# Attention phase: two of the four value-projection tiles moved into the head loop, with the next batch's load, squares, mean and scaling rescheduled and PSUM banks 6 and 7 reassigned

A Trainium2 kernel in raw Bass, reviewed for correctness before it was run.

## The reference

~~~python
import numpy as np
import jax
import jax.numpy as jnp
def _softmax(x, axis=-1):
    return jax.nn.softmax(x, axis=axis)
def _gelu(x):
    return jax.nn.gelu(x, approximate=True)
def _silu(x):
    return jax.nn.silu(x)
def _sigmoid(x):
    return jax.nn.sigmoid(x)
def _layernorm(x, axis=-1, eps=1e-05):
    m = jnp.mean(x, axis=axis, keepdims=True)
    v = jnp.var(x, axis=axis, keepdims=True)
    return (x - m) / jnp.sqrt(v + eps)
def _scatter_add(tgt, idx, src, axis=0):
    return tgt.at[idx].add(src)
def _segment_sum(src, seg, n):
    return jax.ops.segment_sum(src, seg, n)
kernel_name = 'mk_prb_d1_jaxref_r4_c1c510'
def setup_inputs(seed: int=0):
    np.random.seed(seed)
    _w = jnp.asarray
    def _L0_attn_setup():
        import jax, jax.numpy as jnp
        import numpy as np
        EPS = 1e-12
        def _ln(x, g, b):
            m = x.mean(-1, keepdims=True)
            v = x.var(-1, keepdims=True)
            return (x - m) / jnp.sqrt(v + EPS) * g + b
        def _shift(x):
            return jnp.pad(x[:, :-1], ((0, 0), (1, 0), (0, 0)))
        key = jax.random.key(seed)
        ks = jax.random.split(key, 20)
        B, T, H = (4, 512, 512)
        I = 4 * H
        f32 = jnp.float32
        def gamma(k):
            return 1.0 + 0.1 * jax.random.normal(k, (H,), f32)
        def beta(k):
            return 0.1 * jax.random.normal(k, (H,), f32)
        def w(k, i, o):
            return 0.02 * jax.random.normal(k, (i, o), f32)
        return {'x': jax.random.normal(ks[0], (B, T, H), f32), 'ln1_g': gamma(ks[1]), 'ln1_b': beta(ks[2]), 'ln2_g': gamma(ks[3]), 'ln2_b': beta(ks[4]), 'tm_g': gamma(ks[5]), 'tm_b': beta(ks[6]), 'time_decay': -(0.2 + jax.random.uniform(ks[7], (H,), f32)), 'time_first': jax.random.uniform(ks[8], (H,), f32), 'Wk': w(ks[9], H, H), 'Wv': w(ks[10], H, H), 'Wr': w(ks[11], H, H), 'Wo': w(ks[12], H, H), 'bo': jnp.zeros((H,), f32), 'cm_g': gamma(ks[13]), 'cm_b': beta(ks[14]), 'Wck': w(ks[15], H, I), 'Wcv': w(ks[16], I, H), 'Wcr': w(ks[17], H, H)}
    _L0_attn_in = _L0_attn_setup()
    def _L0_ffn_setup():
        import jax, jax.numpy as jnp
        import numpy as np
        B, S, HID = (2, 512, 512)
        NUM_HEADS = 16
        HEAD_DIM = HID // NUM_HEADS
        NUM_EXPERTS = 8
        TOP_K = 2
        INTER = 1024
        EPS = 1e-05
        def _rmsnorm(x, w, eps=EPS):
            return x * jax.lax.rsqrt(jnp.mean(x * x, axis=-1, keepdims=True) + eps) * w
        def _moe(x_flat, Wr, Wg, Wu, Wd):
            T = x_flat.shape[0]
            logits = x_flat @ Wr.T
            top_logits, top_idx = jax.lax.top_k(logits, TOP_K)
            probs = jax.nn.softmax(top_logits, axis=-1)
            cw = jnp.zeros((T, NUM_EXPERTS), x_flat.dtype)
            cw = cw.at[jnp.arange(T)[:, None], top_idx].add(probs)
            hg = jnp.einsum('eih,th->eti', Wg, x_flat)
            hu = jnp.einsum('eih,th->eti', Wu, x_flat)
            y = jnp.einsum('ehi,eti->eth', Wd, jax.nn.silu(hg) * hu)
            return jnp.einsum('eth,te->th', y, cw)
        key = jax.random.key(seed)
        ks = jax.random.split(key, 12)
        sd_h = 1.0 / np.sqrt(HID)
        sd_i = 1.0 / np.sqrt(INTER)
        return {'x': jax.random.normal(ks[0], (B, S, HID), jnp.float32), 'Wq': jax.random.normal(ks[1], (HID, HID), jnp.float32) * sd_h, 'Wk': jax.random.normal(ks[2], (HID, HID), jnp.float32) * sd_h, 'Wv': jax.random.normal(ks[3], (HID, HID), jnp.float32) * sd_h, 'Wo': jax.random.normal(ks[4], (HID, HID), jnp.float32) * sd_h, 'w_ln1': jnp.ones((HID,), jnp.float32), 'w_ln2': jnp.ones((HID,), jnp.float32), 'Wr': jax.random.normal(ks[5], (NUM_EXPERTS, HID), jnp.float32) * sd_h, 'Wg': jax.random.normal(ks[6], (NUM_EXPERTS, INTER, HID), jnp.float32) * sd_h, 'Wu': jax.random.normal(ks[7], (NUM_EXPERTS, INTER, HID), jnp.float32) * sd_h, 'Wd': jax.random.normal(ks[8], (NUM_EXPERTS, HID, INTER), jnp.float32) * sd_i}
    _L0_ffn_in = _L0_ffn_setup()
    _d = {'L0_attn_x': _L0_attn_in['x'], 'L0_attn_ln1_g': _L0_attn_in['ln1_g'], 'L0_attn_ln1_b': _L0_attn_in['ln1_b'], 'L0_attn_ln2_g': _L0_attn_in['ln2_g'], 'L0_attn_ln2_b': _L0_attn_in['ln2_b'], 'L0_attn_tm_g': _L0_attn_in['tm_g'], 'L0_attn_tm_b': _L0_attn_in['tm_b'], 'L0_attn_time_decay': _L0_attn_in['time_decay'], 'L0_attn_time_first': _L0_attn_in['time_first'], 'L0_attn_Wk': _L0_attn_in['Wk'], 'L0_attn_Wv': _L0_attn_in['Wv'], 'L0_attn_Wr': _L0_attn_in['Wr'], 'L0_attn_Wo': _L0_attn_in['Wo'], 'L0_attn_bo': _L0_attn_in['bo'], 'L0_attn_cm_g': _L0_attn_in['cm_g'], 'L0_attn_cm_b': _L0_attn_in['cm_b'], 'L0_attn_Wck': _L0_attn_in['Wck'], 'L0_attn_Wcv': _L0_attn_in['Wcv'], 'L0_attn_Wcr': _L0_attn_in['Wcr'], 'L0_ffn_Wq': _L0_ffn_in['Wq'], 'L0_ffn_Wk': _L0_ffn_in['Wk'], 'L0_ffn_Wv': _L0_ffn_in['Wv'], 'L0_ffn_Wo': _L0_ffn_in['Wo'], 'L0_ffn_w_ln1': _L0_ffn_in['w_ln1'], 'L0_ffn_w_ln2': _L0_ffn_in['w_ln2'], 'L0_ffn_Wr': _L0_ffn_in['Wr'], 'L0_ffn_Wg': _L0_ffn_in['Wg'], 'L0_ffn_Wu': _L0_ffn_in['Wu'], 'L0_ffn_Wd': _L0_ffn_in['Wd']}
    _x0 = _d['L0_attn_x']
    _d['L0_attn_x'] = jax.random.normal(jax.random.fold_in(jax.random.key(seed), 1), (4, 512, 512), dtype=_x0.dtype)
    del _x0
    return _d
def reference(L0_attn_x, L0_attn_ln1_g, L0_attn_ln1_b, L0_attn_ln2_g, L0_attn_ln2_b, L0_attn_tm_g, L0_attn_tm_b, L0_attn_time_decay, L0_attn_time_first, L0_attn_Wk, L0_attn_Wv, L0_attn_Wr, L0_attn_Wo, L0_attn_bo, L0_attn_cm_g, L0_attn_cm_b, L0_attn_Wck, L0_attn_Wcv, L0_attn_Wcr, L0_ffn_Wq, L0_ffn_Wk, L0_ffn_Wv, L0_ffn_Wo, L0_ffn_w_ln1, L0_ffn_w_ln2, L0_ffn_Wr, L0_ffn_Wg, L0_ffn_Wu, L0_ffn_Wd):
    def _L0_attn_ref(x, ln1_g, ln1_b, ln2_g, ln2_b, tm_g, tm_b, time_decay, time_first, Wk, Wv, Wr, Wo, bo, cm_g, cm_b, Wck, Wcv, Wcr):
        import jax, jax.numpy as jnp
        import numpy as np
        EPS = 1e-12
        def _ln(x, g, b):
            m = x.mean(-1, keepdims=True)
            v = x.var(-1, keepdims=True)
            return (x - m) / jnp.sqrt(v + EPS) * g + b
        def _shift(x):
            return jnp.pad(x[:, :-1], ((0, 0), (1, 0), (0, 0)))
        B, T, H = x.shape
        x1 = _ln(x, ln1_g, ln1_b)
        xln = _ln(x1, tm_g, tm_b)
        xs = _shift(xln)
        mix = xln * time_first + xs * (1.0 - time_first)
        v = xln @ Wv
        r = jax.nn.sigmoid(mix @ Wr)
        dec = jnp.exp(time_decay[None, :] * (T - 1 - jnp.arange(T))[:, None])
        vmix = jnp.einsum('bth,th->bh', v, dec)[:, None, :]
        time_out = r * (vmix @ Wo + bo)
        x2 = x + time_out
        xc = _ln(_ln(x2, ln2_g, ln2_b), cm_g, cm_b)
        xcs = _shift(xc)
        kc = jnp.square(jax.nn.relu(xcs @ Wck))
        vc = kc @ Wcv
        rc = jax.nn.sigmoid(xc @ Wcr)
        return x2 + rc * vc
    def _L0_ffn_ref(x, Wq, Wk, Wv, Wo, w_ln1, w_ln2, Wr, Wg, Wu, Wd):
        import jax, jax.numpy as jnp
        import numpy as np
        B, S, HID = (2, 512, 512)
        NUM_HEADS = 16
        HEAD_DIM = HID // NUM_HEADS
        NUM_EXPERTS = 8
        TOP_K = 2
        INTER = 1024
        EPS = 1e-05
        def _rmsnorm(x, w, eps=EPS):
            return x * jax.lax.rsqrt(jnp.mean(x * x, axis=-1, keepdims=True) + eps) * w
        def _moe(x_flat, Wr, Wg, Wu, Wd):
            T = x_flat.shape[0]
            logits = x_flat @ Wr.T
            top_logits, top_idx = jax.lax.top_k(logits, TOP_K)
            probs = jax.nn.softmax(top_logits, axis=-1)
            cw = jnp.zeros((T, NUM_EXPERTS), x_flat.dtype)
            cw = cw.at[jnp.arange(T)[:, None], top_idx].add(probs)
            hg = jnp.einsum('eih,th->eti', Wg, x_flat)
            hu = jnp.einsum('eih,th->eti', Wu, x_flat)
            y = jnp.einsum('ehi,eti->eth', Wd, jax.nn.silu(hg) * hu)
            return jnp.einsum('eth,te->th', y, cw)
        b, s, hid = x.shape
        residual = x
        xn = _rmsnorm(x, w_ln1)
        q = (xn @ Wq.T).reshape(b, s, NUM_HEADS, HEAD_DIM)
        k = (xn @ Wk.T).reshape(b, s, NUM_HEADS, HEAD_DIM)
        v = (xn @ Wv.T).reshape(b, s, NUM_HEADS, HEAD_DIM)
        scale = 1.0 / np.sqrt(HEAD_DIM)
        attn = jnp.einsum('bqhd,bkhd->bhqk', q, k) * scale
        causal = jnp.tril(jnp.ones((s, s), bool))
        attn = jnp.where(causal[None, None], attn, -jnp.inf)
        attn = jax.nn.softmax(attn, axis=-1)
        h = jnp.einsum('bhqk,bkhd->bqhd', attn, v).reshape(b, s, hid)
        x = residual + h @ Wo.T
        residual = x
        xn = _rmsnorm(x, w_ln2)
        moe_out = _moe(xn.reshape(-1, hid), Wr, Wg, Wu, Wd).reshape(b, s, hid)
        return residual + moe_out
    x = L0_attn_x
    xn = _layernorm(x, axis=-1)
    x = x + _L0_attn_ref(xn, L0_attn_ln1_g, L0_attn_ln1_b, L0_attn_ln2_g, L0_attn_ln2_b, L0_attn_tm_g, L0_attn_tm_b, L0_attn_time_decay, L0_attn_time_first, L0_attn_Wk, L0_attn_Wv, L0_attn_Wr, L0_attn_Wo, L0_attn_bo, L0_attn_cm_g, L0_attn_cm_b, L0_attn_Wck, L0_attn_Wcv, L0_attn_Wcr) + _L0_ffn_ref(xn, L0_ffn_Wq, L0_ffn_Wk, L0_ffn_Wv, L0_ffn_Wo, L0_ffn_w_ln1, L0_ffn_w_ln2, L0_ffn_Wr, L0_ffn_Wg, L0_ffn_Wu, L0_ffn_Wd)
    return x
_drawn_inputs = setup_inputs
def setup_inputs(seed=0):
    import zlib
    import numpy as np
    out = dict(_drawn_inputs(seed))
    spreads = {'L0_attn_bo': (0.0, 0.494), 'L0_ffn_w_ln1': (1.0, 0.6), 'L0_ffn_w_ln2': (1.0, 0.6)}
    factors = {'L0_attn_ln1_g': 8.0,
     'L0_attn_ln1_b': 6.775,
     'L0_attn_ln2_g': 8.0,
     'L0_attn_ln2_b': 8.0,
     'L0_attn_tm_g': 8.0,
     'L0_attn_tm_b': 5.715,
     'L0_attn_time_decay': 4.97,
     'L0_attn_time_first': 8.0,
     'L0_attn_Wr': 6.826,
     'L0_attn_cm_g': 8.0,
     'L0_attn_cm_b': 8.0,
     'L0_attn_Wcr': 6.846}
    for name, (base, spread) in spreads.items():
        noise = np.random.default_rng([zlib.crc32(name.encode()), seed]).standard_normal(out[name].shape)
        drawn = base * np.exp(spread * noise) if base else spread * noise
        out[name] = jnp.asarray(drawn.astype(out[name].dtype))
    for name, factor in factors.items():
        out[name] = (out[name] * factor).astype(out[name].dtype)
    return out
~~~

## The kernel before

This version passed the check below.

Parts that the change does not touch are left out, as marked.

~~~python
from contextlib import ExitStack
import concourse.bass as bass
from concourse import mybir
F32 = mybir.dt.float32
F32R = mybir.dt.float32r
BF16 = mybir.dt.bfloat16
ALU = mybir.AluOpType
ACT = mybir.ActivationFunctionType
AX = mybir.AxisListType
P = 128
B, S, H = 4, 512, 512
TT = S // P
HC = H // P
HEADS, HD = 16, 32
E = 8
I_CM = 2048
I_MOE = 1024
CH = 256
CK = CH // P
CHUNKS_CM = I_CM // CH
CHUNKS_E = I_MOE // CH
T_ALL = B * TT
TILE = 256
TP = TILE // P
TILES = (2 * B * S - E) // TILE + E
MAX_TILES = B * S // TILE
ROUTE = 2 * TT * E + 2 * TT
NEG = -1.0e30
LN_EPS = 1e-5
LN12_EPS = 1e-12
RMS_EPS = 1e-5
QK_SCALE = HD ** -0.5
V_TMG, V_TMB, V_TF, V_TD, V_CMG, V_CMB, V_W1, V_W2 = range(8)
R_G1, R_B1, R_G2, R_B2 = range(4)
def mm3(pe, out, w_hi, w_lo, x_hi, x_lo, first, last):
    pe.matmul(out, lhsT=w_hi, rhs=x_hi, start=first, stop=False)
    pe.matmul(out, lhsT=w_hi, rhs=x_lo, start=False, stop=False)
    return pe.matmul(out, lhsT=w_lo, rhs=x_hi, start=False, stop=last)
def time_mix_phase(nc, psum, ident, d):
    ZERO_PARTS = 32
    ZEROS = TILES * TILE * H // (B * ZERO_PARTS * P)
    assert ZEROS * B * ZERO_PARTS * P == TILES * TILE * H
    MOMENTS, AFFINE = 2 * TT + 2, 2 * TT
    STATS_A = 3 * MOMENTS + AFFINE
    STATS_C = 2 * MOMENTS + AFFINE
    with ExitStack() as ctx:
        def sb(name, shape, dt=F32):
            return ctx.enter_context(nc.sbuf_tensor("tm_" + name, shape, dt))
        def sem(name):
            return ctx.enter_context(nc.semaphore("tm_" + name))
        with ExitStack() as shared:
            w_stage = shared.enter_context(nc.sbuf_tensor("tm_w_stage", [P, 3, HC * H], F32))
# ... lines 53 to 79 left out
        A, C = 0, 1
# ... lines 81 to 120 left out
        N_CONST = 7
        CONSTS = HC + 3
        R = TT + 1
# ... lines 124 to 126 left out
        def _(sp):
            def load_x(b):
                sp.dma_start(x_in[:, :, :], d["x"][b].rearrange(tokens, p=P)).then_inc(x_loaded, 16)
            def xn_rows_out(b):
                sp.wait_ge(xn_ready, b * TT + TT)
                sp.dma_start(d["xn"][b].rearrange(tokens, p=P), xn[:, :, :]).then_inc(xn_out, 16)
            def xc_halves_out(b):
                sp.wait_ge(xc_hi_ready, b * HC + HC)
                sp.dma_start(d["xc_hi"][b], xc_hi[:, :, :].bitcast(F32)).then_inc(xc_out, 16)
                sp.wait_ge(xc_lo_ready, b * HC + HC)
                sp.dma_start(d["xc_lo"][b], xc_lo[:, :, :].bitcast(F32)).then_inc(xc_out, 16)
            def sequence(b, before, more, more2):
                sp.wait_ge(xn_out, b * 16 + 16)
                sp.dma_start(xn_res[:, :, :], d["xn"][b].rearrange(tokens, p=P)).then_inc(res_loaded, 16)
                if more:
                    xn_rows_out(b + 1)
# ... lines 143 to 175 left out
        def _(pool):
# ... lines 177 to 180 left out
            def inverse_root(chain, at):
                pool.wait_ge(stat[chain], at + 2 * TT + 1)
                pool.tensor_tensor(rstd[:, chain, :], var_eps[:, chain, :], minus_half[:, :],
                                   ALU.pow).then_inc(rstd_ready[chain], 1)
            def low(dst, src, hi, hi_ready, first, step, ready):
                for c in range(HC):
                    pool.wait_ge(hi_ready, first + step * (c + 1))
                    pool.tensor_tensor(dst[:, c, :], src(c), hi[:, c, :].bitcast(F32), ALU.subtract).then_inc(ready, 1)
            def low_x(b):
                low(x_lo, lambda c: xT[:, c, 1:S + 1], x_hi, x_split, b * 2 * HC, 2, x_lo_ready)
            def low_mix(b):
                low(m_lo, lambda c: mix[:, c, :], m_hi, m_hi_ready, b * HC, 1, m_lo_ready)
            def low_xc(b, xcT):
                low(xc_lo, lambda c: xcT[:, c, :], xc_hi, xc_hi_ready, b * HC, 1, xc_lo_ready)
            def sequence(b, before, more):
                if before:
                    inverse_root(C, (b - 1) * STATS_C)
# ... lines 198 to 222 left out
        def _(act):
            def normed(dst, src, chain, at, ready):
                act.wait_ge(stat[chain], at + MOMENTS)
                for j in range(TT):
# ... lines 227 to 259 left out
            def gate_rc(b, rc):
# ... lines 261 to 264 left out
                act.dma_start(d["rc"][b].rearrange(tokens, p=P), rc[:, :, :]).then_inc(rc_out, 16)
            def sequence(b, before, more):
                if more:
                    norm_x(b + 1)
# ... lines 269 to 301 left out
        def _(dve):
            def moments(chain, src, at, eps):
                for j in range(TT):
                    dve.bn_stats(stats[:, chain, j, :], src[:, j, :]).then_inc(stat[chain], 1)
                dve.wait_ge(stat[chain], at + TT)
                dve.memset(spare[:, 4:5], 0.0)
# ... lines 308 to 311 left out
            def scales(chain, at, turn):
# ... lines 313 to 315 left out
                dve.wait_ge(stat[chain], at + MOMENTS)
            def affine_norm(chain, dst, src, row_g, row_b, at):
                for j in range(TT):
                    dve.scalar_tensor_tensor(dst[:, j, :], src[:, j, :], mv[:, chain, j, 0:1], rows[:, row_g, :],
# ... lines 320 to 353 left out
            def time_sums(b, before):
                for m in range(HC):
                    dve.wait_ge(v_done, b * HC + m + 1)
                    if m:
                        dve.wait_ge(vmix_step, b * (HC + 1) + m)
# ... lines 359 to 365 left out
            def residual(b):
# ... lines 367 to 374 left out
                dve.wait_ge(x2_step, b * 2 * TT + 2 * TT)
            def sequence(b, before, more, more2):
                if more:
                    scales(A, (b + 1) * STATS_A, (b + 1) * 3)
# ... lines 379 to 420 left out
        def _(pe):
            def turn(src, bank, done):
                for c in range(HC):
                    for j in range(TT):
# ... lines 425 to 429 left out
            def turn_xc(b):
                pe.wait_ge(norm_ready[C], b * TT + TT)
                turn(t2, HC, xc_turned)
            def by_token(n, hi, lo, done):
                for j in range(TT):
                    for k in range(HC):
# ... lines 436 to 439 left out
            def v(b):
                for m in range(HC):
                    for k in range(HC):
# ... lines 443 to 447 left out
                        last = mm3(pe, psum[m][:, :], w_hi[:, 0, k, cols], w_lo[:, 0, k, cols],
                                   x_hi[:, k, :], x_lo[:, k, :], k == 0, k == HC - 1)
                    last.then_inc(v_done, 1)
            def r(b):
                pe.wait_ge(m_lo_ready, b * HC + HC)
# ... lines 453 to 459 left out
            def rc(b):
                pe.wait_ge(xc_lo_ready, b * HC + HC)
                by_token(2, xc_hi, xc_lo, rc_done)
            def sequence(b, before, more):
                v(b)
                if before:
# ... lines 466 to 487 left out
def channel_mix_phase(nc, psum, d, routing, acc, stage, first_tile):
    WD = HC * CH
    WW = WD + CK * H
    STEPS = 2 * B
    TURNS = CHUNKS_CM // 2
    tokens = "(j p) h -> p j h"
    with ExitStack() as ctx:
        def sb(nm, shape, dt=F32):
            return ctx.enter_context(nc.sbuf_tensor("cm_" + nm, shape, dt))
        def sem(nm):
            return ctx.enter_context(nc.semaphore("cm_" + nm))
# ... lines 499 to 532 left out
        def _(sp):
# ... lines 534 to 537 left out
            for b in range(B):
                sp.dma_start(x_hi[:, :, b, 2:S + 2].bitcast(F32), d["xc_hi"][b]).then_inc(x_loaded[b], 16)
                sp.dma_start(x_lo[:, :, b, 2:S + 2].bitcast(F32), d["xc_lo"][b]).then_inc(x_loaded[b], 16)
                if b == 0:
                    load(1, 1)
# ... lines 543 to 590 left out
        def _(act):
            def split(u, n, g):
                act.wait_ge(stage_in[u], n * 16 + 16)
                if g is not None:
                    act.wait_ge(y_done, g * TT + 2 * TT)
                act.activation(w_hi[:, u, :], stage[:, u, :], ACT.Copy).then_inc(w_hi_ready[u], 1)
            def up(g, s):
                for m in range(CK):
# ... lines 599 to 620 left out
        def _(dve):
            dve.memset(x_hi[:, :, :, 0:2].bitcast(F32), 0.0).then_inc(zeroed, 1)
            dve.memset(x_lo[:, :, :, 0:2].bitcast(F32), 0.0).then_inc(zeroed, 1)
            dve.memset(spare[:, 1:2], 0.0).then_inc(a_full, CK)
            dve.memset(spare[:, 2:3], 0.0).then_inc(y_done, 2 * TT)
# ... lines 626 to 704 left out
class Router:
    MEMBER, SLOTS, DONE = 1, 18 + E, 21 + E
    def __init__(self, nc, ctx, rank_bank, total_bank, routing):
        def sb(nm, shape, dt=F32):
            return ctx.enter_context(nc.sbuf_tensor("rt_" + nm, shape, dt))
        def sem(nm):
            return ctx.enter_context(nc.semaphore("rt_" + nm))
# ... lines 712 to 800 left out
def experts_phase(nc, psum, ident, routing, first_tile, d):
    C = CHUNKS_E
    WU, WD = HC * CH, 2 * HC * CH
    WW = WD + CK * H
    STAGES = C
    G = TILES * C
    TURNS = TILES // 2
# ... lines 808 to 810 left out
    with ExitStack() as ctx:
        def sb(nm, shape, dt=F32):
            return ctx.enter_context(nc.sbuf_tensor("ex_" + nm, shape, dt))
        def sem(nm):
            return ctx.enter_context(nc.semaphore("ex_" + nm))
# ... lines 816 to 847 left out
        UP, DOWN = slice(0, WD), slice(WD, WW)
# ... lines 849 to 891 left out
        def _(act):
            def split_up(g, n, c):
                act.wait_ge(stage_in[c], n * 16 + 16)
                act.activation(w_hi[:, c % 2, UP], stage[c][:, UP], ACT.Copy).then_inc(wu_hi_ready, 1)
            def split_down(g, c):
                act.activation(w_hi[:, c % 2, DOWN], stage[c][:, DOWN], ACT.Copy).then_inc(wd_hi_ready, 1)
            def split_x(n, p):
                act.wait_ge(turned, n + 3)
# ... lines 900 to 943 left out
        def _(dve):
            def low(dst, src, hi):
                return dve.tensor_tensor(dst, src, hi.bitcast(F32), ALU.subtract)
            def split_up(g, c):
                dve.wait_ge(wu_hi_ready, g + 1)
                low(w_lo[:, c % 2, UP], stage[c][:, UP], w_hi[:, c % 2, UP]).then_inc(wu_lo_ready, 1)
            def split_down(g, c):
                dve.wait_ge(wd_hi_ready, g + 1)
                low(w_lo[:, c % 2, DOWN], stage[c][:, DOWN], w_hi[:, c % 2, DOWN]).then_inc(wd_lo_ready, 1)
            def split_x(n, p):
                for k in range(HC):
# ... lines 955 to 1041 left out
def combine_phase(nc, routing, acc, d):
    slots, _, weights = routing
    tokens = "(j p) h -> p j h"
    with ExitStack() as ctx:
        def sb(nm, shape, dt=F32):
            return ctx.enter_context(nc.sbuf_tensor("co_" + nm, shape, dt))
        def sem(nm):
            return ctx.enter_context(nc.semaphore("co_" + nm))
# ... lines 1050 to 1079 left out
                        dve.scalar_tensor_tensor(acc[:, t, :], y[:, t, n, :], weights[:, n, b, j:j + 1], acc[:, t, :],
                                                 ALU.mult, ALU.add).then_inc(added, 1)
def attention_phase(nc, psum, ident, ident_bf, causal, causal_t, d):
    N_W = 3
    LAG = 10
    WO_AT = LAG + 12
    SETS = HEADS // 2
    PAIR = 2 * HD
    PAIRS = HEADS // 2
    def high_by_dve(n):
        return n >= HEADS - LAG
    BY_DVE = [high_by_dve(n) for n in range(HEADS)].count(True)
    def rounded(n, by_dve):
        return [high_by_dve(m) for m in range(n + 1)].count(by_dve)
    V_HI_COLS, V_HI_STEP, V_HI_TILE = 7 * HD, 4 * HD, 3 * HD
    V_LO_COLS, V_LO_STEP, V_LO_TILE = 3 * HD, 2 * HD, HD
    S_AT = {3: (0, 0), 2: (1, 0), 0: (1, 3 * P), 1: (2, 0)}
    PT_AT = {0: (0, 0), 1: (1, 0), 3: (1, 3 * P), 2: (2, 0)}
    PT_PARTS = ((0, 512), (512, 512), (1024, 256))
    PT_COLS = 512 + 512 + 256
    STACK = 3 * HD
# ... lines 1101 to 1103 left out
    with ExitStack() as ctx:
        def sb(name, shape, dt=F32):
            return ctx.enter_context(nc.sbuf_tensor("at_" + name, shape, dt))
        def shared(*tensors):
            with ExitStack() as shared_ctx:
                return [shared_ctx.enter_context(nc.sbuf_tensor("at_" + name, shape, dt)) for name, shape, dt in tensors]
        def sem(name):
            return ctx.enter_context(nc.semaphore("at_" + name))
# ... lines 1112 to 1208 left out
        route_out = sem("route_out")
        pre_out = sem("pre_out")
        tokens = "(j p) h -> p j h"
        block = ctx.enter_context(nc.Block())
        def value_columns(values, step, j, place):
            return values[:, j * PAIRS:(j + 1) * PAIRS, place * step:place * step + HD]
        def value_products(j, place):
            return psum[j][:, :].rearrange("p (pair place n) -> p pair place n", place=2, n=HD)[:, :, place, :]
        @block.sync
        def _(sp):
            def load_x(b):
                sp.dma_start(xn[:, :, :], d["xn"][b].rearrange(tokens, p=P)).then_inc(xn_loaded, 16)
            def stack_halves(dst, halves, loaded):
                for g, half in enumerate(halves):
                    for n in range(4):
                        sp.dma_start(dst[g * HD:(g + 1) * HD, n * HC:(n + 1) * HC, :].bitcast(F32),
                                     half[n * HD:(n + 1) * HD, :, :].bitcast(F32)).then_inc(loaded, 16)
            def stack_q():
                stack_halves(q2, (q_hi, q_hi, q_lo), q2_in)
            def stack_k():
                stack_halves(k2, (k_hi, k_lo, k_hi), k2_in)
                sp.dma_start(k2[STACK:STACK + 1, :, :].bitcast(F32),
                             ones[:, :]).then_inc(k2_in, 16)
            def maxima(b):
                for n in range(2):
                    sp.wait_ge(max_rows_ready, b * 2 + n + 1)
                    sp.dma_start(
                        q2[STACK:STACK + 1, n * SETS:(n + 1) * SETS, :].bitcast(F32),
                        max_rows[:, :].bitcast(F32)).then_inc(max_in, 16)
            def residual(b):
                sp.wait_ge(turned_scores_done, b * HEADS + SETS)
                sp.dma_start(wo, d["w_at"][N_W].rearrange("p (k n) -> p k n", k=HC)).then_inc(wo_in, 16)
                sp.dma_start(xp, d["xn"][b].rearrange(tokens, p=P)).then_inc(res_loaded, 16)
                sp.wait_ge(turned_scores_done, b * HEADS + HEADS)
                sp.dma_start(base, d["x2"][b].rearrange(tokens, p=P)).then_inc(res_loaded, 16)
# ... lines 1244 to 1249 left out
            def route_rows_out(b):
                sp.wait_ge(routes_ready, b + 1)
                sp.dma_start(d["route"][b], routes[:, :]).then_inc(route_out, 16)
            load_x(0)
            sp.dma_start(vecs[:, :, :], d["vecs"]).then_inc(const_in, 16)
            sp.dma_start(wr[:, :, :], d["w_r"]).then_inc(const_in, 16)
# ... lines 1256 to 1258 left out
            sp.wait_ge(consts_ready, 7)
            sp.wait_ge(q_lo_ready, HC)
            stack_q()
            sp.wait_ge(k_lo_ready, HC)
            stack_k()
            with sp.Fori(0, B - 1) as b:
                sp.wait_ge(v_done, b * TT + TT)
                load_x(b + 1)
                maxima(b)
                residual(b)
                rows_out(b)
                sp.wait_ge(q_lo_ready, b * HC + 2 * HC)
                stack_q()
                sp.wait_ge(logits_done, b + 1)
                stack_k()
                route_rows_out(b)
            maxima(B - 1)
            residual(B - 1)
            rows_out(B - 1)
            route_rows_out(B - 1)
            sp.wait_ge(rows_sent, 16 * B)
            sp.wait_ge(pre_out, 16 * B)
            sp.wait_ge(route_out, 16 * (B + 1))
        @block.gpsimd
        def _(pool):
# ... lines 1284 to 1295 left out
            for place in range(2):
                at = 2 * HD + place * V_HI_STEP
                pool.memset(v_hi[:, :, at:at + HD].bitcast(F32), 1.0).then_inc(consts_ready, 1)
            pool.memset(spare[:, 2:3], 0.0).then_inc(route_out, 16)
            def tail(b):
# ... lines 1301 to 1306 left out
            with pool.Fori(0, B - 1) as b:
                inverse_root(0, b + 1)
                tail(b)
            tail(B - 1)
        @block.scalar
        def _(act):
            def squares(n, src, unused, b):
                for j in range(TT):
                    if n:
                        act.wait_ge(xp_ready, b * TT + j + 1)
                    act.activation(unused[:, j, :], src[:, j, :], ACT.Square,
                                   accum_out=sq[:, n, j:j + 1]).then_inc(sq_ready[n], 1)
            def scaled(n, dst, src, b):
                act.wait_ge(rstd_ready[n], b + 1)
                for j in range(TT):
                    act.activation(dst[:, j, :], src[:, j, :], ACT.Copy,
                                   scale=rstd[:, n, j:j + 1]).then_inc(norm_ready[n], 1)
            def high(dst, bank, done, ready, b, gain=None):
                for c in range(HC):
                    act.wait_ge(done, b * HC + c + 1)
                    act.activation(dst[:, c, :], psum[bank + c][:, :], ACT.Copy,
                                   scale=1.0 if gain is None else vecs[:, gain, c:c + 1]).then_inc(ready, 1)
            def high_v(b):
                for j in range(TT):
                    act.wait_ge(v_done, b * TT + j + 1)
                    for place in range(2):
                        act.activation(value_columns(v_hi, V_HI_STEP, j, place), value_products(j, place),
                                       ACT.Copy).then_inc(v_hi_ready, 1)
            def max_row(b, n, bank):
                act.wait_ge(max_turned, b * 2 + n + 1)
                if n:
# ... lines 1338 to 1340 left out
            def exps(b, i):
                act.wait_ge(turned_scores_done, b * HEADS + i + 1)
                if i >= 2:
                    act.wait_ge(p_lo_ready, b * HEADS + i - 1)
                for n, (at, cols) in enumerate(PT_PARTS):
                    act.activation(p_full[i % 2][:, at:at + cols], psum[3 + n][:, 0:cols], ACT.Exp,
                                   scale=QK_SCALE).then_inc(exp_ready, 1)
# ... lines 1348 to 1355 left out
                    act.wait_ge(o_ready, b * HEADS // 2 + n)
                act.activation(sums_rec[0:PAIR, :], psum[6 + n % 2][PAIR:2 * PAIR, :], ACT.Ln).then_inc(rec_ready, 1)
                act.wait_ge(rec_ready, b * HEADS + 2 * n + 1)
                act.activation(sums_rec[0:PAIR, :], sums_rec[0:PAIR, :], ACT.Exp, scale=-1.0).then_inc(rec_ready, 1)
            def heads(b, more):
                for s in range(HEADS + LAG + 2):
                    if s == 4 and more:
                        act.wait_ge(xn_loaded, b * 16 + 32)
                        squares(0, xn, o, b + 1)
                    if s == SETS:
                        max_row(b, 0, 7)
                    if s == LAG - 1 and more:
                        scaled(0, xn, xn, b + 1)
                    if s == HEADS:
                        max_row(b, 1, 0)
                    if LAG <= s < HEADS + LAG:
                        exps(b, s - LAG)
                    if s >= LAG + 3 and (s - LAG) % 2:
                        inverse_sums(b, (s - LAG - 3) // 2)
                    if s == WO_AT:
                        high_wo(b)
# ... lines 1377 to 1394 left out
            act.wait_ge(xn_loaded, 16)
            squares(0, xn, junk1, 0)
            scaled(0, xn, xn, 0)
            def high_w(n):
                if n:
                    act.wait_ge(w_in[n], 16)
                act.activation(w_hi[:, n, :, :].rearrange("p k n -> p (k n)"), w_stage[:, n, :],
                               ACT.Copy).then_inc(w_hi_ready, 1)
            act.wait_ge(const_in, 48)
            high_w(0)
            high(x_hi, 0, x_turned, x_hi_ready, 0, V_W1)
            for n in range(1, N_W):
                high_w(n)
            act.wait_ge(w_lo_ready, N_W)
            high(q_hi, 0, q_done, q_hi_ready, 0)
            high(k_hi, 0, k_done, k_hi_ready, 0)
            high_v(0)
            with act.Fori(0, B - 1) as b:
                heads(b, True)
                high_o(b)
                act.wait_ge(o_lo_ready, b * HC + HC)
                high(x_hi, 0, x_turned, x_hi_ready, b + 1, V_W1)
                residual(b)
                high(q_hi, 0, q_done, q_hi_ready, b + 1)
                turned_rows(b)
                high(k_hi, 0, k_done, k_hi_ready, b + 1)
                route_odds(b)
                high_v(b + 1)
            heads(B - 1, False)
            high_o(B - 1)
            residual(B - 1)
            turned_rows(B - 1)
            route_odds(B - 1)
        @block.vector
        def _(dve):
            def mean(n, b):
                dve.wait_ge(sq_ready[n], b * TT + TT)
                dve.tensor_scalar(mean_sq[:, n, :], sq[:, n, :], 1.0 / H, RMS_EPS, ALU.mult,
                                  ALU.add).then_inc(mean_ready[n], 1)
            def low(dst, bank, hi, hi_ready, ready, b, gain=None):
                for c in range(HC):
                    dve.wait_ge(hi_ready, b * HC + c + 1)
                    if gain is None:
                        i = dve.tensor_tensor(dst[:, c, :], psum[bank + c][:, :], hi[:, c, :].bitcast(F32), ALU.subtract)
                    else:
                        i = dve.scalar_tensor_tensor(dst[:, c, :], psum[bank + c][:, :], vecs[:, gain, c:c + 1],
                                                     hi[:, c, :].bitcast(F32), ALU.mult, ALU.subtract)
                    i.then_inc(ready, 1)
# ... lines 1443 to 1446 left out
                                      ALU.subtract).then_inc(wo_lo_ready, 1)
            def low_o(b):
                for c in range(HC):
                    dve.wait_ge(o_hi_ready, b * HC + c + 1)
                    dve.tensor_tensor(o_lo[:, c, :], o[:, c, :], o_hi[:, c, :].bitcast(F32),
                                      ALU.subtract).then_inc(o_lo_ready, 1)
            def low_v(b):
                for j in range(TT):
                    dve.wait_ge(v_hi_ready, b * 2 * TT + j * 2 + 2)
                    for place in range(2):
                        dve.tensor_tensor(value_columns(v_lo, V_LO_STEP, j, place), value_products(j, place),
                                          value_columns(v_hi, V_HI_STEP, j, place).bitcast(F32),
                                          ALU.subtract).then_inc(v_lo_ready, 1)
            def maxima(b, n, bank0):
                dve.wait_ge(scores_done, b * HEADS + n + 1)
                i = stack(n)[3]
# ... lines 1463 to 1466 left out
            def split_probs(b, i):
                if high_by_dve(i):
# ... lines 1469 to 1472 left out
                    dve.wait_ge(p_hi_by_dve, b * BY_DVE + rounded(i, True))
                else:
                    dve.wait_ge(p_hi_by_act, b * (HEADS - BY_DVE) + rounded(i, False))
                dve.tensor_tensor(p_lo[i % 2][:, :], p_full[i % 2][:, :], p_hi[i % 2][:, :].bitcast(F32),
                                  ALU.subtract).then_inc(p_lo_ready, 1)
            def output(b, n):
                c, half, _, _ = stack(2 * n)
                own = slice(half * PAIR, (half + 1) * PAIR)
                dve.wait_ge(rec_ready, b * HEADS + 2 * n + 2)
                dve.tensor_tensor(o[own, c, :], psum[6 + n % 2][0:PAIR, :], sums_rec[0:PAIR, :],
                                  ALU.mult).then_inc(o_ready, 1)
            def heads(b, more):
                for s in range(HEADS + LAG + 3):
                    if s < HEADS:
                        maxima(b, s, 3 * (s % 2) if s < LAG else 0)
                    if s == LAG - 4 and more:
                        mean(0, b + 1)
                    if s >= LAG + 4 and (s - LAG) % 2 == 0:
                        output(b, (s - LAG - 4) // 2)
                    if LAG <= s < HEADS + LAG:
                        split_probs(b, s - LAG)
                    if s == WO_AT:
                        low_wo(b)
# ... lines 1496 to 1501 left out
            def per_tile(x):
                return x.unsqueeze(2).to_broadcast([P, TT, E])
            def routing(b):
                steps = [0]
                def step(i):
                    i.then_inc(route, 1)
                    steps[0] += 1
                    dve.wait_ge(route, b * 15 + steps[0])
                def one_hot(dst, src, n):
                    step(dve.tensor_reduce(top[:, n, :], src[:, :, :], AX.X, ALU.max))
                    step(dve.tensor_tensor(hit[:, :, :], src[:, :, :], per_tile(top[:, n, :]), ALU.is_equal))
# ... lines 1513 to 1529 left out
            def low_w(n):
                dve.wait_ge(w_hi_ready, n + 1)
                dve.tensor_tensor(w_lo[:, n, :, :].rearrange("p k n -> p (k n)"), w_stage[:, n, :],
                                  w_hi[:, n, :, :].rearrange("p k n -> p (k n)").bitcast(F32),
                                  ALU.subtract).then_inc(w_lo_ready, 1)
            mean(0, 0)
            low_w(0)
            dve.wait_ge(const_in, 48)
            dve.wait_ge(x_turned, HC)
            low(x_lo, 0, x_hi, x_hi_ready, x_lo_ready, 0, V_W1)
            for n in range(1, N_W):
                low_w(n)
            dve.wait_ge(w_lo_ready, N_W)
            dve.wait_ge(consts_ready, 7)
            low(q_lo, 0, q_hi, q_hi_ready, q_lo_ready, 0)
            low(k_lo, 0, k_hi, k_hi_ready, k_lo_ready, 0)
            low_v(0)
            with dve.Fori(0, B - 1) as b:
                heads(b, True)
                low_o(b)
                dve.wait_ge(x_turned, b * HC + 2 * HC)
                low(x_lo, 0, x_hi, x_hi_ready, x_lo_ready, b + 1, V_W1)
                residual(b)
                low(q_lo, 0, q_hi, q_hi_ready, q_lo_ready, b + 1)
                low(k_lo, 0, k_hi, k_hi_ready, k_lo_ready, b + 1)
                routing(b)
                low_v(b + 1)
            heads(B - 1, False)
            low_o(B - 1)
            residual(B - 1)
            routing(B - 1)
        @block.tensor
        def _(pe):
            def turn(src, bank, done):
                for c in range(HC):
                    for j in range(TT):
                        i = pe.transpose(psum[bank + c][:, j * P:(j + 1) * P], src[:, j, c * P:(c + 1) * P], ident)
                    i.then_inc(done, 1)
            def by_feature(n, bank, done):
                for m in range(HC):
                    for k in range(HC):
                        cols = slice(m * P, (m + 1) * P)
                        last = mm3(pe, psum[bank + m][:, :], w_hi[:, n, k, cols], w_lo[:, n, k, cols],
                                   x_hi[:, k, :], x_lo[:, k, :], k == 0, k == HC - 1)
                    last.then_inc(done, 1)
            def by_token(hi, lo, wh, wl, bank, done):
                for j in range(TT):
                    for k in range(HC):
# ... lines 1578 to 1591 left out
            def turned_scores(n):
# ... lines 1593 to 1599 left out
                last.then_inc(turned_scores_done, 1)
            def turn_maxima(n, bank):
                for j in range(TT):
                    i = pe.transpose(psum[bank][0:SETS, j * P:(j + 1) * P], row_max[:, j, n * SETS:(n + 1) * SETS], ident)
                i.then_inc(max_turned, 1)
            def head_output(b, n):
# ... lines 1606 to 1610 left out
                for kt in range(TT):
                    bank, col = PT_AT[kt]
                    at = slice(bank * S + col, bank * S + col + (TT - kt) * P)
                    queries = slice(kt * P, S)
                    pair = kt * PAIRS + c * 2 + half
                    high = v_hi[:, pair, place * V_HI_TILE:place * V_HI_TILE + 2 * PAIR]
                    low = v_lo[:, pair, place * V_LO_TILE:place * V_LO_TILE + PAIR]
                    pe.matmul(out[:, queries], lhsT=high, rhs=p_hi[n % 2][:, at], start=(place == 0 and kt == 0), stop=False)
                    pe.matmul(out[0:PAIR, queries], lhsT=low, rhs=p_hi[n % 2][:, at], start=False, stop=False)
                    last = pe.matmul(out[:, queries], lhsT=high, rhs=p_lo[n % 2][:, at], start=False,
                                     stop=(place == 1 and kt == TT - 1))
                last.then_inc(heads_done, 1)
            def heads(b, more):
                pe.wait_ge(v_lo_ready, b * 2 * TT + 2 * TT)
                pe.wait_ge(q2_in, (b + 1) * 16 * 12)
                pe.wait_ge(k2_in, (b + 1) * 16 * 13)
                for s in range(HEADS + LAG + 2):
                    if s < HEADS:
                        before = s - 2 if s <= LAG else s - 1
                        if before >= 0:
                            pe.wait_ge(max_step, (b * HEADS + before + 1) * TT)
                        scores(s, 3 * (s % 2) if s < LAG else 0)
                    if s == SETS:
                        pe.wait_ge(max_step, (b * HEADS + SETS) * TT)
                        turn_maxima(0, 7)
                    if s == HEADS:
                        pe.wait_ge(max_step, (b * HEADS + HEADS) * TT)
                        turn_maxima(1, 0)
                    i = s - LAG
                    if 0 <= i < HEADS:
                        if i % SETS == 0:
                            pe.wait_ge(max_in, b * 32 + (i // SETS + 1) * 16)
                        if i == 0:
                            pe.wait_ge(max_step, (b * HEADS + LAG) * TT)
                        else:
                            pe.wait_ge(exp_ready, (b * HEADS + i) * 3)
                        turned_scores(i)
                    if i >= 2:
                        head_output(b, i - 2)
                if more:
                    pe.wait_ge(exp_ready, (b * HEADS + HEADS) * 3)
                    prepare(b + 1)
            def prepare(b):
                pe.wait_ge(norm_ready[0], b * TT + TT)
                turn(xn, 0, x_turned)
            def q(b):
                pe.wait_ge(x_lo_ready, b * HC + HC)
                by_feature(0, 0, q_done)
            def k(b):
                pe.wait_ge(q_lo_ready, b * HC + HC)
                by_feature(1, 0, k_done)
            def v(b):
                pe.wait_ge(k_lo_ready, b * HC + HC)
                by_token(x_hi, x_lo, w_hi[:, 2, :, :], w_lo[:, 2, :, :], 0, v_done)
            def project(b):
                pe.wait_ge(wo_lo_ready, b * HC + HC)
                pe.wait_ge(o_lo_ready, b * HC + HC)
                by_token(o_hi, o_lo, wo_hi, wo_lo, 4, proj_done)
            def turn_rows(b):
                pe.wait_ge(norm_ready[1], b * TT + TT)
                turn(rows, 4, rows_turned)
            def experts_logits(b, more):
                pe.wait_ge(xT_ready, b * HC + HC)
                for j in range(TT):
                    if j == TT - 1 and more:
                        pe.wait_ge(k_lo_ready, b * HC + 2 * HC)
                        pe.wait_ge(pre_out, b * 16 + 16)
# ... lines 1678 to 1701 left out
def constants(nc, ident, ident_bf, causal, causal_t, d):
    with ExitStack() as ctx:
        filled = ctx.enter_context(nc.semaphore("c_filled"))
# ... lines 1705 to 1720 left out
def build(nc, d):
    for name, shape in (("xn", [B, S, H]), ("x2", [B, S, H]), ("rc", [B, S, H]), ("pre", [B, S, H]),
# ... lines 1723 to 1725 left out
        d[name] = nc.dram_tensor("scratch_" + name, shape, F32, kind="Internal").ap()
    with ExitStack() as ctx:
        psum = [ctx.enter_context(nc.psum_tensor(f"bank{n}", [P, 512], F32)) for n in range(8)]
        ident = ctx.enter_context(nc.sbuf_tensor("ident", [P, P], F32))
        ident_bf = ctx.enter_context(nc.sbuf_tensor("ident_bf", [P, P], BF16))
        causal = ctx.enter_context(nc.sbuf_tensor("causal", [P, P], BF16))
        causal_t = ctx.enter_context(nc.sbuf_tensor("causal_t", [P, P], BF16))
        routing = (ctx.enter_context(nc.sbuf_tensor("slots", [P, 2, B, TT], mybir.dt.int32)),
                   ctx.enter_context(nc.sbuf_tensor("experts", [P, TILES], mybir.dt.int32)),
                   ctx.enter_context(nc.sbuf_tensor("weights", [P, 2, B, TT], F32)))
# ... lines 1736 to 1738 left out
        acc = ctx.enter_context(nc.sbuf_tensor("acc", [P, T_ALL, H], F32))
        with ExitStack() as shared:
            stage = shared.enter_context(nc.sbuf_tensor("cm_stage", [P, 2, (HC + 2 * CK) * CH], F32))
        first_tile = (ctx.enter_context(nc.sbuf_tensor("first_x", [P, TP, H], F32)),
                      ctx.enter_context(nc.sbuf_tensor("first_w", [P, 2 * HC * CH + CK * H], F32)),
                      ctx.enter_context(nc.sbuf_tensor("moe_gain", [P, 8, HC], F32)))
# ... lines 1745 to 1747 left out
def kernel(**inputs):
# ... lines 1749 to 1778 left out
    d = {n[3:]: nc.dram_tensor(n, a.shape, F32, kind="ExternalInput").ap() for n, a in arrays.items()}
    d["out"] = nc.dram_tensor("out", [B, S, H], F32, kind="ExternalOutput").ap()
# ... lines 1781 to 1784 left out
~~~

## The change

The value projection is no longer finished before the head loop starts. Token tiles 2 and 3 are computed in halves during the first `LAG` steps, when PSUM banks 6 and 7 are idle, so that TensorE has work while VectorE takes the row maxima and scoring starts sooner. Because the projection's operands now live longer, the load of the next batch's `xn`, its squares, its mean and its scaling move to later steps and are spread out. The first transpose of the maxima moves from bank 7 to bank 6 to leave bank 7 to value tile 3.

~~~diff
--- before.py
+++ after.py
@@ -1082,8 +1082,11 @@
 def attention_phase(nc, psum, ident, ident_bf, causal, causal_t, d):
     N_W = 3
     LAG = 10
     WO_AT = LAG + 12
+    V_AT = {TT - 2: (LAG - 5, LAG - 4), TT - 1: (LAG - 2, LAG - 1)}
+    SQUARES_AT = {LAG + 2: (0, 1), LAG + 3: (2, 3)}
+    SCALED_AT = {HEADS + 2 * j: j for j in range(TT)}
     SETS = HEADS // 2
     PAIR = 2 * HD
     PAIRS = HEADS // 2
     def high_by_dve(n):
@@ -1211,10 +1214,12 @@
         tokens = "(j p) h -> p j h"
         block = ctx.enter_context(nc.Block())
         def value_columns(values, step, j, place):
             return values[:, j * PAIRS:(j + 1) * PAIRS, place * step:place * step + HD]
+        def value_bank(j):
+            return 4 + j if j in V_AT else j
         def value_products(j, place):
-            return psum[j][:, :].rearrange("p (pair place n) -> p pair place n", place=2, n=HD)[:, :, place, :]
+            return psum[value_bank(j)][:, :].rearrange("p (pair place n) -> p pair place n", place=2, n=HD)[:, :, place, :]
         @block.sync
         def _(sp):
             def load_x(b):
                 sp.dma_start(xn[:, :, :], d["xn"][b].rearrange(tokens, p=P)).then_inc(xn_loaded, 16)
@@ -1228,10 +1233,13 @@
             def stack_k():
                 stack_halves(k2, (k_hi, k_lo, k_hi), k2_in)
                 sp.dma_start(k2[STACK:STACK + 1, :, :].bitcast(F32),
                              ones[:, :]).then_inc(k2_in, 16)
-            def maxima(b):
+            def maxima(b, more):
                 for n in range(2):
+                    if n == 1 and more:
+                        sp.wait_ge(v_done, b * TT + TT)
+                        load_x(b + 1)
                     sp.wait_ge(max_rows_ready, b * 2 + n + 1)
                     sp.dma_start(
                         q2[STACK:STACK + 1, n * SETS:(n + 1) * SETS, :].bitcast(F32),
                         max_rows[:, :].bitcast(F32)).then_inc(max_in, 16)
@@ -1261,19 +1269,17 @@
             stack_q()
             sp.wait_ge(k_lo_ready, HC)
             stack_k()
             with sp.Fori(0, B - 1) as b:
-                sp.wait_ge(v_done, b * TT + TT)
-                load_x(b + 1)
-                maxima(b)
+                maxima(b, True)
                 residual(b)
                 rows_out(b)
                 sp.wait_ge(q_lo_ready, b * HC + 2 * HC)
                 stack_q()
                 sp.wait_ge(logits_done, b + 1)
                 stack_k()
                 route_rows_out(b)
-            maxima(B - 1)
+            maxima(B - 1, False)
             residual(B - 1)
             rows_out(B - 1)
             route_rows_out(B - 1)
             sp.wait_ge(rows_sent, 16 * B)
@@ -1309,26 +1315,26 @@
                 tail(b)
             tail(B - 1)
         @block.scalar
         def _(act):
-            def squares(n, src, unused, b):
-                for j in range(TT):
+            def squares(n, src, unused, b, tiles=range(TT)):
+                for j in tiles:
                     if n:
                         act.wait_ge(xp_ready, b * TT + j + 1)
                     act.activation(unused[:, j, :], src[:, j, :], ACT.Square,
                                    accum_out=sq[:, n, j:j + 1]).then_inc(sq_ready[n], 1)
-            def scaled(n, dst, src, b):
+            def scaled(n, dst, src, b, tiles=range(TT)):
                 act.wait_ge(rstd_ready[n], b + 1)
-                for j in range(TT):
+                for j in tiles:
                     act.activation(dst[:, j, :], src[:, j, :], ACT.Copy,
                                    scale=rstd[:, n, j:j + 1]).then_inc(norm_ready[n], 1)
             def high(dst, bank, done, ready, b, gain=None):
                 for c in range(HC):
                     act.wait_ge(done, b * HC + c + 1)
                     act.activation(dst[:, c, :], psum[bank + c][:, :], ACT.Copy,
                                    scale=1.0 if gain is None else vecs[:, gain, c:c + 1]).then_inc(ready, 1)
-            def high_v(b):
-                for j in range(TT):
+            def high_v(b, tiles):
+                for j in tiles:
                     act.wait_ge(v_done, b * TT + j + 1)
                     for place in range(2):
                         act.activation(value_columns(v_hi, V_HI_STEP, j, place), value_products(j, place),
                                        ACT.Copy).then_inc(v_hi_ready, 1)
@@ -1358,15 +1364,18 @@
                 act.wait_ge(rec_ready, b * HEADS + 2 * n + 1)
                 act.activation(sums_rec[0:PAIR, :], sums_rec[0:PAIR, :], ACT.Exp, scale=-1.0).then_inc(rec_ready, 1)
             def heads(b, more):
                 for s in range(HEADS + LAG + 2):
-                    if s == 4 and more:
+                    if s in SQUARES_AT and more:
                         act.wait_ge(xn_loaded, b * 16 + 32)
-                        squares(0, xn, o, b + 1)
+                        squares(0, xn, o, b + 1, SQUARES_AT[s])
                     if s == SETS:
-                        max_row(b, 0, 7)
-                    if s == LAG - 1 and more:
-                        scaled(0, xn, xn, b + 1)
+                        max_row(b, 0, 6)
+                    for j in V_AT:
+                        if s == V_AT[j][1]:
+                            high_v(b, (j,))
+                    if s in SCALED_AT and more:
+                        scaled(0, xn, xn, b + 1, (SCALED_AT[s],))
                     if s == HEADS:
                         max_row(b, 1, 0)
                     if LAG <= s < HEADS + LAG:
                         exps(b, s - LAG)
@@ -1407,9 +1416,9 @@
                 high_w(n)
             act.wait_ge(w_lo_ready, N_W)
             high(q_hi, 0, q_done, q_hi_ready, 0)
             high(k_hi, 0, k_done, k_hi_ready, 0)
-            high_v(0)
+            high_v(0, range(TT - len(V_AT)))
             with act.Fori(0, B - 1) as b:
                 heads(b, True)
                 high_o(b)
                 act.wait_ge(o_lo_ready, b * HC + HC)
@@ -1418,9 +1427,9 @@
                 high(q_hi, 0, q_done, q_hi_ready, b + 1)
                 turned_rows(b)
                 high(k_hi, 0, k_done, k_hi_ready, b + 1)
                 route_odds(b)
-                high_v(b + 1)
+                high_v(b + 1, range(TT - len(V_AT)))
             heads(B - 1, False)
             high_o(B - 1)
             residual(B - 1)
             turned_rows(B - 1)
@@ -1449,10 +1458,10 @@
                 for c in range(HC):
                     dve.wait_ge(o_hi_ready, b * HC + c + 1)
                     dve.tensor_tensor(o_lo[:, c, :], o[:, c, :], o_hi[:, c, :].bitcast(F32),
                                       ALU.subtract).then_inc(o_lo_ready, 1)
-            def low_v(b):
-                for j in range(TT):
+            def low_v(b, tiles):
+                for j in tiles:
                     dve.wait_ge(v_hi_ready, b * 2 * TT + j * 2 + 2)
                     for place in range(2):
                         dve.tensor_tensor(value_columns(v_lo, V_LO_STEP, j, place), value_products(j, place),
                                           value_columns(v_hi, V_HI_STEP, j, place).bitcast(F32),
@@ -1482,11 +1491,14 @@
                 dve.tensor_tensor(o[own, c, :], psum[6 + n % 2][0:PAIR, :], sums_rec[0:PAIR, :],
                                   ALU.mult).then_inc(o_ready, 1)
             def heads(b, more):
                 for s in range(HEADS + LAG + 3):
+                    for j in V_AT:
+                        if s == V_AT[j][1] + 1:
+                            low_v(b, (j,))
                     if s < HEADS:
                         maxima(b, s, 3 * (s % 2) if s < LAG else 0)
-                    if s == LAG - 4 and more:
+                    if s == LAG + 5 and more:
                         mean(0, b + 1)
                     if s >= LAG + 4 and (s - LAG) % 2 == 0:
                         output(b, (s - LAG - 4) // 2)
                     if LAG <= s < HEADS + LAG:
@@ -1542,9 +1554,9 @@
             dve.wait_ge(w_lo_ready, N_W)
             dve.wait_ge(consts_ready, 7)
             low(q_lo, 0, q_hi, q_hi_ready, q_lo_ready, 0)
             low(k_lo, 0, k_hi, k_hi_ready, k_lo_ready, 0)
-            low_v(0)
+            low_v(0, range(TT - len(V_AT)))
             with dve.Fori(0, B - 1) as b:
                 heads(b, True)
                 low_o(b)
                 dve.wait_ge(x_turned, b * HC + 2 * HC)
@@ -1552,9 +1564,9 @@
                 residual(b)
                 low(q_lo, 0, q_hi, q_hi_ready, q_lo_ready, b + 1)
                 low(k_lo, 0, k_hi, k_hi_ready, k_lo_ready, b + 1)
                 routing(b)
-                low_v(b + 1)
+                low_v(b + 1, range(TT - len(V_AT)))
             heads(B - 1, False)
             low_o(B - 1)
             residual(B - 1)
             routing(B - 1)
@@ -1620,20 +1632,23 @@
                     last = pe.matmul(out[:, queries], lhsT=high, rhs=p_lo[n % 2][:, at], start=False,
                                      stop=(place == 1 and kt == TT - 1))
                 last.then_inc(heads_done, 1)
             def heads(b, more):
-                pe.wait_ge(v_lo_ready, b * 2 * TT + 2 * TT)
+                pe.wait_ge(v_lo_ready, b * 2 * TT + 2 * (TT - len(V_AT)))
                 pe.wait_ge(q2_in, (b + 1) * 16 * 12)
                 pe.wait_ge(k2_in, (b + 1) * 16 * 13)
                 for s in range(HEADS + LAG + 2):
                     if s < HEADS:
                         before = s - 2 if s <= LAG else s - 1
                         if before >= 0:
                             pe.wait_ge(max_step, (b * HEADS + before + 1) * TT)
                         scores(s, 3 * (s % 2) if s < LAG else 0)
+                    for j in V_AT:
+                        if s in V_AT[j]:
+                            value_half(j, V_AT[j].index(s))
                     if s == SETS:
                         pe.wait_ge(max_step, (b * HEADS + SETS) * TT)
-                        turn_maxima(0, 7)
+                        turn_maxima(0, 6)
                     if s == HEADS:
                         pe.wait_ge(max_step, (b * HEADS + HEADS) * TT)
                         turn_maxima(1, 0)
                     i = s - LAG
@@ -1658,11 +1673,20 @@
                 by_feature(0, 0, q_done)
             def k(b):
                 pe.wait_ge(q_lo_ready, b * HC + HC)
                 by_feature(1, 0, k_done)
+            def value_half(j, half):
+                cols = slice(j * P, (j + 1) * P)
+                for k in range(half * HC // 2, (half + 1) * HC // 2):
+                    last = mm3(pe, psum[value_bank(j)][:, :], x_hi[:, k, cols], x_lo[:, k, cols],
+                               w_hi[:, 2, k, :], w_lo[:, 2, k, :], k == 0, k == HC - 1)
+                if half:
+                    last.then_inc(v_done, 1)
             def v(b):
                 pe.wait_ge(k_lo_ready, b * HC + HC)
-                by_token(x_hi, x_lo, w_hi[:, 2, :, :], w_lo[:, 2, :, :], 0, v_done)
+                for j in range(TT - len(V_AT)):
+                    for half in range(2):
+                        value_half(j, half)
             def project(b):
                 pe.wait_ge(wo_lo_ready, b * HC + HC)
                 pe.wait_ge(o_lo_ready, b * HC + HC)
                 by_token(o_hi, o_lo, wo_hi, wo_lo, 4, proj_done)
~~~

## The check

The check is the build for the chip, then a run in the instruction-level simulator with its race detector on. The run must end, and the outputs must be finite and agree with the reference within bounds. The ways it can end:

A. it passes
B. a data race: two accesses to the same memory (SBUF, PSUM or DRAM) that nothing orders, a PSUM bank conflict among them
C. a semaphore race: a wait that different increments can meet, or an increment or clear that is not ordered with a wait and can change what the wait sees
D. deadlock or hang: instructions wait on each other for ever, whether the build finds the cycle, the simulator stops, or the run times out
E. NaN or inf turns up in an output or on the way
F. wrong values: finite, but they differ from the reference by more than the check allows
G. a read of memory that was never written or still holds another tile's data, or an access out of bounds
H. the build refuses the kernel: no space, an operand or instruction that the hardware rules do not allow, or a check of the builder such as low-precision accumulation
I. the chip stops the program with an error

## The review, before the run

With `LAG` = 10 the tables are: tile 2 on PE at s = 5, 6, ACT at 6, DVE at 7, bank 6; tile 3 on PE at 8, 9, ACT at 9, DVE at 10, bank 7. Squares run at 12 and 13, scaling at 16, 18, 20, 22, and the mean at 15.

**Bank 6.** PE writes tile 2, ACT reads it after `v_done`, and DVE reads it after `v_hi_ready`. `turn_maxima(0, 6)` overwrites it at s=8, after `pe.wait_ge(max_step, (b * HEADS + SETS) * TT)`. DVE emits `low_v(b, (2,))` at s=7 ahead of `maxima(7)`, so the count of eight heads lies behind those reads. `max_row(b, 0, 6)` then reads the bank, and the next writer is `head_output` of head 0 at s=12. The `max_in` wait at s=10 covers that read through SP.

**Bank 7.** Tile 3 stays open from s=8 to s=9. Only scores (banks 0–5) and the bank 6 transpose come between, so no start flag clears its bits. DVE reads it at s=10 before `maxima(10)`. The bank's next writer is head 2 at s=14, after the `max_step` wait for 14 heads.

**Banks 0–3.** The entry wait is now `b * 2 * TT + 4`, covering tiles 0 and 1 in banks 0 and 1. Banks 2 and 3 last held k, and `v` waits on `k_lo_ready`. Older uses of banks 6 and 7 (projection, turned rows, perhaps logits) precede routing, which precedes `low_v(b, range(2))` on DVE.

**v_hi and v_lo for tiles 2 and 3.** PE no longer waits for the full `v_lo_ready`. Head 0's output at s=12 follows the s=11 `max_step` wait, whose last increment comes from `maxima(10)`, after `low_v(3)` in the DVE stream. This relies on a later DVE completion implying earlier ones, which in-order execution gives. The kernel already relies on that property on PE, where only the last matmul of a group increments.

**Counts.** Per batch `v_done` rises 2+2, and `v_hi_ready` and `v_lo_ready` rise 4+4, in order of j. Every wait matches, including the last batch, because the V steps do not depend on `more`. `sq_ready[0]` and `norm_ready[0]` still gain four per batch.

**x_hi and x_lo live until s=9.** Waits such as `dve.wait_ge(x_turned, HC)` suggest that `x_lo` shares bytes with `xn`, and the `o_lo_ready` wait suggests `x_hi` shares with `o`. Both stay safe: `load_x(b + 1)` waits for all four `v_done`, and squares wait for that load. Exponentials start only after PE s=10, so sharing with the probability buffers would be safe too. `max_rows`, written at s=8, would be unsafe if it shared these bytes; the declarations are not shown.

**Scratch `o`.** Squares write it at ACT s=12 and 13, and DVE `output(b, 0)` writes it at s=14, before `mean` waits on `sq_ready`. `rec_ready` for that output comes from `inverse_sums(b, 0)`, later in ACT's s=13 than the squares. It is ordered by ACT's stream, not by a direct wait. This place deserves the least trust.

**In-place scaling.** `scaled` overwrites `xn` after `rstd_ready`, which follows the mean and all four squares.

**Deadlock.** SP sends maxima 0 (ACT s=8), then waits for PE s=9, then loads, then sends maxima 1. ACT s=12 needs that load. DVE s=15 needs ACT s=13. ACT s=16 needs Pool after DVE s=15. PE s=18 needs ACT s=16. Every edge points back to an earlier step.

**Operands and numerics.** `value_half` uses x as the stationary and w as the moving operand with the same three products over four k; start is at k=0 and stop at k=3. `by_token` remains for the projection. The local `k` does not disturb the function `k`.

Chances: A 83%, B 9%, C 1%, D 2%, E 0.5%, F 2%, G 1%, H 1%, I 0.5%.

Forecast: A.

## The result

The version passed the check.

## Which parts matter

Each of these was run through the same check:

- the change without its part at lines 1624 to 1664 (from `pe.wait_ge(v_lo_ready, b * 2 * TT + 2 * TT)`) of the kernel before: deadlocked ("DeadlockException: Deadlock detected! / simulate(): machine quiescent with 11 timeline(s) still parked — deadlock: /   core 0 I-1937: parked on SemWait { wait: SyncWait { sync_type: semaphore, id: 170, ant_name: Some("at_max_rows_ready"), wait_mode: sem_ge_reg, wait_value: None, wait_reg: Some("SP_tmp_1934") }, receive_overhead_ns: 0 }")

## Why

**Entry to the head loop.** The run with the PE part left out tests this place. That run restores three things at once: the old wait `pe.wait_ge(v_lo_ready, b * 2 * TT + 2 * TT)`, the whole projection in `v`, and the maxima transpose in bank 7. It deadlocks.

Counting batch 0 gives the cycle. DVE runs `low_v(0, range(TT - len(V_AT)))`, which brings `v_lo_ready` to 4. In its head loop, `maxima(0, ...)` at s=0 comes before `low_v(b, (2,))` at s=7 and waits for `scores_done`. On PE the wait for 8 stands before `scores(0, ...)`. PE therefore waits for increments that lie behind DVE's wait, and DVE waits for scores that lie behind PE's wait.

SP, parked on `at_max_rows_ready`, is a victim. ACT's `max_row` at s=8 needs the transpose that PE would issue at its s=8. The tool text shows only SP's wait out of 11. The PE and DVE cycle is counted from the code.

The change asks for `2 * (TT - len(V_AT))` = 4, which DVE has already given.

**Late readers of tiles 2 and 3.** No direct wait on 8 remains in the printed lines. Head 0's product is issued at PE s=12, after the `max_step` wait at s=11 for 11 heads. The last of those increments come from `maxima(10)`, which DVE issues after `low_v(b, (3,))` in the same step. Moving that `low_v` behind its step's `maxima` would remove this cover at s=11, though the s=12 wait would still come before the product. Not run.

**Banks 6 and 7.** Tile 3 is an open sum in bank 7 from s=8 to s=9, and the first maxima transpose falls at s=8, between the halves. `turn_maxima(0, 6)` keeps it out. Left at 7 with the rest of the change, it would write partitions 0 to 7 of the open sum. Not run.

In bank 6, DVE's read of tile 2 precedes `maxima(7)`, whose increments the transpose awaits. ACT's read of the maxima precedes `max_in`, which PE awaits at s=10, before head 0 writes the bank at s=12.

**Place of the load.** ACT waits for `xn_loaded` at s=12, before `max_row(b, 1, 0)` at s=16. SP calls `load_x(b + 1)` before its second `max_rows_ready` wait. Placed after that wait, SP would wait for ACT's s=16 while ACT at s=12 waited for SP's load. Not run. The load's own wait for all four `v_done` keeps it behind PE's last use of `x_lo` at s=9, should that tensor share bytes with `xn`.

**Scratch in `o`.** Squares write `o` on ACT at s=12 and 13. DVE's `output(b, 0)` writes it at s=14 after `rec_ready`, which `inverse_sums(b, 0)` raises later in ACT's s=13. Squares placed after that call would lose this order.

**Not settled.** Only one part was left out, with its pieces together, so no run separates the wait from the bank move or the halves. What `x_hi`, `x_lo` and `max_rows` share is in lines left out. The full run met no race or wrong value there.

## On a chip

The cover for tiles 2 and 3 rests on a later DVE increment implying earlier DVE writes. The Trainium skill's TensorE page calls the VectorE queue strict FIFO, but no chip run is shown. The Trainium skill's PSUM page says engines that touch one bank and quadrant together raise an error and may return wrong data, so a pass in the simulator is not a chip measurement of banks 6 and 7. Whether scoring starts sooner is shown by nothing.

## The review in hindsight

The forecast was right. The deciding step was counting each moved tile against the waits that remain. It found that the entry wait covers tiles 0 and 1, and that the s=11 `max_step` wait covers `low_v(3)` because it stands before `maxima(10)` in DVE's stream. The bank 6 and bank 7 paragraphs closed the other risk line by line.

One gap is real. The deadlock paragraph starts at SP's maxima and never walks PE's entry wait against DVE's s=0 wait for scores. The run with the PE part left out deadlocks there by the count above. The review treated the lowered threshold as coverage of banks 0 and 1 and did not say that the old value, with `low_v` moved into the steps, could never be met. One risk that the review named, bytes that `max_rows` might share, could not be settled from the printed lines.

## What to carry to other kernels

When work moves from before a loop into its steps, recount every wait at the loop's entry: a threshold that still includes the moved work can stand in front of the instructions which let that work run. Change the producer, the consumers and the entry wait together; here the consumers moved without the PE side deadlocked. When reading such a deadlock, do not take the printed waiter for a member of the cycle: place each engine's wait and the awaited increment in code order first.
